# A change to a kernel

A Trainium2 kernel in raw Bass. Each change is traced through the code before it is run; then its result is given, and at the end why.

## The inputs

From the reference program:

~~~python
kernel_name = 'mk_sandwich_d1_jaxref_r8_f4ca7e'
~~~

The reference program's inputs, by name, type and shape:

~~~text
L0_attn_x: float32 [8, 512, 128]
L0_attn_w_q: float32 [16, 64, 128]
L0_attn_w_k: float32 [16, 64, 128]
L0_attn_w_v: float32 [16, 64, 128]
L0_attn_w_o: float32 [1024, 128]
L0_ffn_wqkv: float32 [2, 128, 1536]
L0_ffn_q_scale: float32 [2, 64]
L0_ffn_k_scale: float32 [2, 64]
L0_ffn_wo: float32 [2, 512, 128]
L0_ffn_ln_g: float32 [2, 128]
L0_ffn_ln_b: float32 [2, 128]
L0_ffn_w1: float32 [2, 128, 682]
L0_ffn_b1: float32 [2, 682]
L0_ffn_w2: float32 [2, 341, 128]
L0_ffn_b2: float32 [2, 128]
~~~

## The kernel

This version passes the check below. Parts that the changes do not touch are left out, as marked.

~~~python
from contextlib import ExitStack
import numpy as np
import concourse.bass as bass
from concourse import mybir
F32 = mybir.dt.float32
F32R = mybir.dt.float32r
F16 = mybir.dt.float16
BF16 = mybir.dt.bfloat16
ALU = mybir.AluOpType
ACT = mybir.ActivationFunctionType
AX = mybir.AxisListType
P = 128
BATCH, T, C = 8, 512, 128
NT = T // P
# ... lines 15 to 17 left out
LH, LD = 8, 64
LPAIRS = LH // 2
INNER = LH * LD
# ... lines 21 to 23 left out
EPS = 1e-5
MASKED = -1e30
SW = [P * (j + 1) for j in range(NT)]
SO = [sum(SW[:j]) for j in range(NT)]
SCORES = sum(SW)
# ... lines 29 to 35 stand in the diff
    def at(self, it, n):
        if isinstance(it, tuple):
            l, b = it
            return l * (BATCH * self.per + self.over) + b * self.per + (n + self.credit)
        return it * self.per + (n + self.credit)
class Steps:
    def __init__(self, eng, raised):
        self.eng, self.raised, self.n, self.it = eng, raised, 0, 0
    def start(self, it):
        self.it, self.n = it, 0
    def did(self, ins):
        ins.then_inc(self.raised.sem, 1)
        self.n += 1
    def settle(self):
        self.eng.wait_ge(self.raised.sem, self.raised.at(self.it, self.n))
    def end(self):
        assert self.n == self.raised.per, (self.n, self.raised.per)
def sandwich(nc, x, w_q, w_k, w_v, w_o, wqkv, q_scale, k_scale, wo, ln_g, ln_b, w1, b1, w2, b2,
             ident_c, causal_c, band_c, rope_cos_c, rope_sin_c, out):
    ctx = ExitStack()
    with ctx:
# ... lines 57 to 60 left out
        def sig(name, per, credit=0, over=0):
            return Signal(nc, ctx, name, per, credit, over)
        bank = [ctx.enter_context(nc.psum_tensor(f"bank{i}", [P, 512], F32)) for i in range(6)]
        wide = ctx.enter_context(nc.psum_tensor("wide", [P, 1024], F32))
        ypart = bank[3]
        x1 = sb("x1", [P, (BATCH + 1) * NT, C])
        xf = sb("xf", [P, (BATCH + 1) * NT, C])
# ... lines 68 to 80 left out
        wol = [sb(f"wol_{s}", [P, LPAIRS, C], F32R) for s in ("hi", "lo")]
# ... lines 82 to 107 left out
        xs = xh
        sq, rot_a, rot_b, qk0 = (work[:, 2 * INNER * n:2 * INNER * (n + 1)] for n in range(4))
        qk1 = sb("qk1", [P, 2 * INNER])
        qk = (qk0, qk1)
        ssq = sb("ssq", [P, 2 * LH])
# ... lines 113 to 116 left out
        vb = [v[:, :, :].rearrange("p t (a c n) -> p (t a) c n", a=2, c=LPAIRS) for v in vv]
# ... lines 118 to 123 left out
        ot = [mid[n][:, :].rearrange("p (c t) -> p c t", c=LPAIRS) for n in range(2)]
# ... lines 125 to 133 left out
        n_step = sig("n_step", 2 * NT)
        a_step = sig("a_step", 2 * NT * 2 + NT + PAIRS + 1)
        a_left = sig("a_left", NT, NT)
        xh_ready, xt_ps, xt_hi, xt_lo = sig("xh_ready", NT), sig("xt_ps", 1), sig("xt_hi", 1), sig("xt_lo", 1)
        v_ps, v_hi, v_lo = sig("v_ps", 8), sig("v_hi", 8), sig("v_lo", 8)
        z_ps, z_hi, z_lo = sig("z_ps", H), sig("z_hi", H), sig("z_lo", H)
        s_ps, s_max, s_exp = sig("scores_ps", H * NT), sig("scores_max", H * NT), sig("probs_ready", H * NT, H * NT)
        pt_ps, pt_hi, pt_lo = sig("pt_ps", 3 * H), sig("pt_hi", 3 * H), sig("pt_lo", 3 * H, 3 * H)
# ... lines 142 to 159 stand in the diff
        c_step = sig("c_step", NT * 2)
        chs, chs_dma, chn = sig("chs", 1), sig("chs_dma", 32), sig("chn", NT, NT)
        ct_ps, ct_hi, ct_lo = sig("ct_ps", 1), sig("ct_hi", 1), sig("ct_lo", 1)
        cg_ps, ca_ps, cgel, cu = sig("cg_ps", 3), sig("ca_ps", 3), sig("cgel", 3), sig("cu", 3, 3)
        cu_hi, cu_lo = sig("cu_hi", 3), sig("cu_lo", 3)
        co_ps, co_sb, co_back, cx = sig("co_ps", 1), sig("co_sb", 1), sig("co_back", 1), sig("cx", 1, 1)
        d_step, d_out = sig("d_step", 3 * NT), sig("d_out", 1)
        n_root = sig("n_var", 1), sig("n_rstd", 1)
        a_root = sig("a_var", 2), sig("a_rstd", 2)
        c_root = sig("c_var", 1), sig("c_rstd", 1)
        d_root = sig("d_var", 1), sig("d_rstd", 1)
        def hold(eng, semaphore, value):
            eng.wait_ge(semaphore, value)
            eng.sem_inc(held, 1)
# ... lines 174 to 176 left out
        def layer_norm(dve, steps, src, root, it, k, dst, last):
            for j in range(NT):
                steps.did(dve.bn_stats(stats[:, j, :], src(j)))
            hold(dve, steps.raised.sem, steps.raised.at(steps.it, steps.n))
# ... lines 181 to 183 left out
            dve.tensor_scalar(vare[:, :], mv[:, :, 1], EPS, None, ALU.add).then_inc(root[0].sem, 1)
# ... lines 185 to 195 left out
        def three(pe, acc, left, right, start=True, stop=True):
            pe.matmul(acc, left[0], right[0], start=start, stop=False)
            pe.matmul(acc, left[0], right[1], start=False, stop=False)
            return pe.matmul(acc, left[1], right[0], start=False, stop=stop)
        def cut(pair, f):
            return [f(t) for t in pair]
# ... lines 202 to 212 left out
        def _(sp):
            sp.dma_start(ident[:, :], ident_c).then_inc(s_const, 16)
            sp.dma_start(raw_q, w_q.rearrange("h d c -> d h c")).then_inc(s_weights, 16)
            sp.dma_start(raw_k, w_k.rearrange("h d c -> d h c")).then_inc(s_weights, 16)
            sp.dma_start(raw_v, w_v.rearrange("(g a) d c -> (a d) g c", a=2)).then_inc(s_weights, 16)
            sp.dma_start(raw_o, w_o.rearrange("(g p) c -> p g c", p=P)).then_inc(s_weights, 16)
            sp.dma_start(raw_causal, causal_c).then_inc(s_const, 16)
            sp.dma_start(raw_band, band_c).then_inc(s_const, 16)
            sp.dma_start(x1[:, 0:BATCH * NT, :], x.rearrange("b (j p) c -> p (b j) c", p=P)).then_inc(s_x, 16)
            sp.dma_start(rope[:, 0, :, :, :], rope_cos_c.rearrange("(j p) a d -> p j a d", p=P)).then_inc(s_const, 16)
            sp.dma_start(rope[:, 1, :, :, :], rope_sin_c.rearrange("(j p) a d -> p j a d", p=P)).then_inc(s_const, 16)
            barrier(sp, 1)
            barrier(sp, 2)
            with sp.Fori(0, DEPTH) as l:
                def layer(w, pattern="o a b -> (o a) b", **kw):
                    return w[bass.ds(l, 1)].rearrange(pattern, **kw)
                sp.dma_start(raw_qkv, layer(wqkv)).then_inc(s_lw, 16)
                sp.dma_start(raw_wo, layer(wo, "o (g p) c -> p (o g) c", p=P)).then_inc(s_lw, 16)
                sp.dma_start(raw_w1, layer(w1)).then_inc(s_lw, 16)
                for n, (r0, rows) in enumerate(HC):
                    sp.dma_start(raw_w2[0:rows, n, :], layer(w2)[r0:r0 + rows, :]).then_inc(s_lw, 16)
                for n, v in enumerate((ln_g, ln_b, b2)):
                    sp.dma_start(cols[:, n:n + 1], layer(v, "o (c k) -> (o c) k", k=1)).then_inc(s_lw, 16)
                for n in range(6):
                    r0, rows = HC[n % 3]
                    r0 += HID * (n // 3)
                    sp.dma_start(cols[0:rows, 3 + n:4 + n],
                                 layer(b1, "o (c k) -> (o c) k", k=1)[r0:r0 + rows, :]).then_inc(s_lw, 16)
                for n, v in enumerate((q_scale, k_scale)):
                    row = v[bass.ds(l, 1), :]
                    sp.dma_start(qks[:, 0, n, :], row.to_broadcast([P, LD])).then_inc(s_lw, 16)
# ... lines 244 to 249 stand in the diff
                    sp.wait_ge(chn.sem, chn.at(it, 0))
                    sp.dma_start(hs[1:P, :, C // 2:], xf[0:P - 1, bass.ds(b * NT, NT), C // 2:]).then_inc(chs_dma.sem, 16)
                    sp.dma_start(hs[0:1, 1:NT, C // 2:], xf[P - 1:P, bass.ds(b * NT, NT - 1), C // 2:]).then_inc(chs_dma.sem, 16)
                barrier(sp, l * 3 + 5)
            with sp.Fori(0, BATCH) as b:
                sp.wait_ge(d_out.sem, d_out.at(b, 1))
                sp.dma_start(out[bass.ds(b, 1)].rearrange("o (j p) c -> p (o j) c", p=P),
                             x1[:, bass.ds(b * NT, NT), :]).then_inc(s_out, 16)
            sp.wait_ge(s_out, 16 * BATCH)
        @block.gpsimd
        def _(pool):
            pool.memset(hs[0:1, 0:1, C // 2:], 0.0).then_inc(pre_pool, 1)
            pool.memset(mhalf[:, :], -0.5).then_inc(pre_pool, 1)
            pool.sem_inc(p_step.sem, p_step.credit)
            for t in (x1, xf):
                pool.memset(t[:, BATCH * NT:, :], 0.0).then_inc(pre_pool, 1)
# ... lines 266 to 272 left out
            with pool.Fori(0, DEPTH) as l:
                for t in kt:
                    z = t[:, :, :, :].bitcast(F32)
                    pool.memset(z[0:DK, :, 1, :], 0.0).then_inc(pre_pool, 1)
                    pool.memset(z[DK:P, :, 0, :], 0.0).then_inc(pre_pool, 1)
                for t in xt:
                    pool.memset(t[DK:P, 0:1].bitcast(F32), 0.0).then_inc(pre_pool, 1)
                for t in vb:
# ... lines 281 to 320 stand in the diff
                    pool.wait_ge(chn.sem, chn.at(it, 0))
                    pool.tensor_copy(hs[:, :, 0:C // 2], xf[:, bass.ds(b * NT, NT), 0:C // 2]).then_inc(chs.sem, 1)
                    inverse_root(pool, c_root, it, 0)
                    for n in range(3):
                        rows = HC[n][1]
# ... lines 326 to 329 left out
            with pool.Fori(0, BATCH) as b:
                inverse_root(pool, d_root, b, 0)
        @block.scalar
        def _(act):
# ... lines 334 to 404 left out
            def b_exp(it, j, p):
                q = j * LPAIRS + p
                act.wait_ge(bmax.sem, bmax.at(it, q + 1))
                m0 = 1 if j % NT == 0 else 0
                w = LD * (3 - m0)
                for e in range(2):
                    act.activation(lprob[:, q % 2, m0:3, e, :],
                                   bank[q % 2][:, e * w:(e + 1) * w].rearrange("p (m n) -> p m n", n=LD), ACT.Exp,
                                   bias=lneg[:, q % 4, e:e + 1],
# ... lines 414 to 426 stand in the diff
                vp = bank[4][:, :].rearrange("p (c e n) -> p c e n", c=LPAIRS, e=2)
                for r in range(2):
                    for e in range(2):
                        copy(vb[0][DK * e:DK * e + DK, 2 * (j % NT) + r, :, DK * e:DK * e + DK],
                             vp[DK * r:DK * r + DK, :, e, :]).then_inc(bv_hi.sem, 1)
            def b_qt(it, j):
                act.wait_ge(bqt_ps.sem, bqt_ps.at(it, j + 1))
                copy(qt[0][:, j % 2, :, :].rearrange("p c n -> p (c n)"), wide[:, 0:512]).then_inc(bqt_hi.sem, 1)
                for e in range(2):
                    copy(kt[0][DK * e:DK * e + DK, :, e, P * (j % NT):P * (j % NT) + P],
                         wide[DK * e:DK * e + DK, 512:1024].rearrange("p (c n) -> p c n", c=LPAIRS)).then_inc(bqt_hi.sem, 1)
            def b_ot(it, j):
                act.wait_ge(bot_ps.sem, bot_ps.at(it, j + 1))
                copy(ot[0][:, :, P * j:P * j + P], bank[5][:, :].rearrange("p (c n) -> p c n", c=LPAIRS)).then_inc(bot_hi.sem, 1)
            act.sem_inc(bexp.sem, bexp.credit)
            with act.Fori(0, DEPTH) as l:
                act.wait_ge(s_lw, (l + 1) * 16 * 21)
                copy(wl[0][:, :], raw_qkv).then_inc(lay_act, 1)
                copy(wol[0][:, :, :], raw_wo).then_inc(lay_act, 1)
# ... lines 446 to 448 left out
                copy(w1l[0][:, :], w1g[:, :]).then_inc(lay_act, 1)
                barrier(act, l * 3 + 3)
                def b_xt(it, b):
                    act.wait_ge(bxt_ps.sem, bxt_ps.at(it, b + 1))
# ... lines 453 to 484 stand in the diff
                with act.Fori(0, BATCH) as b:
                    it = l * BATCH + b
                    act.wait_ge(ct_ps.sem, ct_ps.at(it, 1))
                    copy(xt[0][:, :], bank[5][:, :]).then_inc(ct_hi.sem, 1)
                    def c_uhi(n):
                        rows = HC[n][1]
                        act.wait_ge(cu.sem, cu.at(it, n + 1))
# ... lines 492 to 504 left out
        def _(dve):
# ... lines 506 to 556 left out
            def ahead(b):
                nsteps = Steps(dve, n_step)
                nsteps.start(b)
                layer_norm(dve, nsteps, lambda j: x1[:, bass.ds(b * NT + j, 1), :].rearrange("p o c -> p (o c)"),
                           n_root, b, 0, lambda j: xh[:, j, :], xh_ready)
                nsteps.end()
            dve.sem_inc(a_left.sem, a_left.credit)
            steps = Steps(dve, a_step)
# ... lines 565 to 568 left out
            with dve.Fori(0, BATCH) as b:
# ... lines 570 to 604 left out
                hold(dve, a_back.sem, a_back.at(b, 1))
# ... lines 606 to 609 left out
                hold(dve, steps.raised.sem, steps.raised.at(steps.it, steps.n))
                layer_norm(dve, steps, tile_of(x1), a_root, b, 1, tile_of(xf), None)
                steps.settle()
                steps.end()
            barrier(dve, 2)
            half = LD // 2
            def b_rot(it, j, part):
                src = wide[:, :].rearrange("p (a h d) -> p a h d", a=2, h=LH)
                ra = rot_a[:, :].rearrange("p (a h d) -> p a h d", a=2, h=LH)
                rb = rot_b[:, :].rearrange("p (a h d) -> p a h d", a=2, h=LH)
                def table(f, lo, hi):
# ... lines 621 to 627 stand in the diff
                                      ALU.mult).then_inc(r_step.sem, 1)
# ... lines 629 to 634 stand in the diff
                dve.wait_ge(bs_ps.sem, bs_ps.at(it, q + 1))
                dve.tensor_reduce(lneg[:, q % 4, :], bank[q % 2][:, 0:2 * w].rearrange("p (e n) -> p e n", e=2),
# ... lines 637 to 643 stand in the diff
            def b_v(it, j):
                dve.wait_ge(bv_hi.sem, bv_hi.at(it, 4 * j + 4))
                vp = bank[4][:, :].rearrange("p (c e n) -> p c e n", c=LPAIRS, e=2)
                for r in range(2):
                    for e in range(2):
                        v = [t[DK * e:DK * e + DK, 2 * (j % NT) + r, :, DK * e:DK * e + DK] for t in vb]
                        low(v[1], vp[DK * r:DK * r + DK, :, e, :], v[0]).then_inc(bv_lo.sem, 1)
            def b_qt(it, j):
                dve.wait_ge(bqt_hi.sem, bqt_hi.at(it, 3 * j + 3))
                q = [t[:, j % 2, :, :].rearrange("p c n -> p (c n)") for t in qt]
                low(q[1], wide[:, 0:512], q[0]).then_inc(bqt_lo.sem, 1)
                for e in range(2):
                    k = [t[DK * e:DK * e + DK, :, e, P * (j % NT):P * (j % NT) + P] for t in kt]
                    low(k[1], wide[DK * e:DK * e + DK, 512:1024].rearrange("p (c n) -> p c n", c=LPAIRS), k[0]).then_inc(bqt_lo.sem, 1)
            def b_ot(it, j):
                dve.wait_ge(bot_hi.sem, bot_hi.at(it, j + 1))
                o = [t[:, :, P * j:P * j + P] for t in ot]
                low(o[1], bank[5][:, :].rearrange("p (c n) -> p c n", c=LPAIRS), o[0]).then_inc(bot_lo.sem, 1)
            def b_norm(it, j, steps):
                dve.wait_ge(by_ps.sem, by_ps.at(it, j + 1))
                steps.did(dve.reciprocal(linv[:, :], lsum[:, j % 2, :]))
                steps.settle()
# ... lines 666 to 672 stand in the diff
                dve.wait_ge(s_lw, (l + 1) * 16 * 21)
                dve.tensor_scalar(w1g[:, :], raw_w1, cols[:, 0:1], None, ALU.mult).then_inc(lay_dve, 1)
                n = 1
                for f in range(2):
# ... lines 677 to 679 left out
                for k, (full, pair) in enumerate(((raw_qkv, cut(wl, lambda t: t[:, :])),
                                                  (raw_wo, cut(wol, lambda t: t[:, :, :])),
                                                  (raw_w2[:, 0:2, :], cut(w2l, lambda t: t[:, 0:2, :])),
# ... lines 683 to 688 left out
                for c0, r in ((0, P), (2, HC[2][1])):
                    w = 2 if c0 == 0 else 1
                    dve.tensor_tensor(b1f[0:r, :].rearrange("p (a c) -> p a c", a=2)[:, :, c0:c0 + w],
                                      bank[0][0:r, 0:6].rearrange("p (a c) -> p a c", a=2)[:, :, c0:c0 + w],
                                      cols[0:r, 3:9].rearrange("p (a c) -> p a c", a=2)[:, :, c0:c0 + w],
                                      ALU.add).then_inc(lay_dve, 1)
                    n += 1
                assert n == 16
                barrier(dve, l * 3 + 3)
                def b_xt(it, b):
                    dve.wait_ge(bh_hi.sem, bh_hi.at(it, 2 * b + 2))
# ... lines 700 to 736 stand in the diff
                barrier(dve, l * 3 + 4)
                with dve.Fori(0, BATCH) as b:
                    it = l * BATCH + b
                    csteps.start(it)
                    here = bass.ds(b * NT, NT)
                    dve.wait_ge(chs.sem, chs.at(it, 1))
                    hold(dve, chs_dma.sem, chs_dma.at(it, 32))
                    layer_norm(dve, csteps, lambda j: hs[:, j, :], c_root, it, 0, lambda j: xh[:, j, :], chn)
# ... lines 745 to 747 left out
                    for n in range(3):
# ... lines 749 to 753 left out
                        dve.scalar_tensor_tensor(ugl[0:rows, n % 2, :], bank[2 + n % 2][0:rows, :], b1f[0:rows, n:n + 1],
                                                 gel[0:rows, n % 2, :], ALU.add, ALU.mult).then_inc(cu.sem, 1)
                    dve.wait_ge(co_back.sem, co_back.at(it, 1))
                    dve.tensor_tensor(xf[:, here, :], bank[5][:, :].rearrange("p (j c) -> p j c", j=NT),
                                      xf[:, here, :], ALU.add).then_inc(cx.sem, 1)
                barrier(dve, l * 3 + 5)
            with dve.Fori(0, BATCH) as b:
# ... lines 761 to 766 left out
                dve.tensor_tensor(x1[:, here, :], x1[:, here, :], xh[:, :, :], ALU.add).then_inc(d_out.sem, 1)
                dve.wait_ge(d_out.sem, d_out.at(b, 1))
        @block.tensor
        def _(pe):
            pe.wait_ge(s_const, 80)
            pe.wait_ge(s_weights, 64)
            for n in range(4):
                for k in range(4):
                    h = 4 * n + k
                    mm = pe.matmul(bank[n][:, P * k:P * k + P], raw_q[:, h, :], raw_k[:, h, :], start=True, stop=True)
                mm.then_inc(pre_pe, 1)
            for n in range(2):
                for k in range(4):
                    mm = pe.transpose(bank[4 + n][:, P * k:P * k + P], raw_v[:, 4 * n + k, :], ident[:, :])
# ... lines 781 to 797 left out
            def a_turn(b, h, g):
# ... lines 799 to 801 left out
                for k, (i, j) in enumerate(TG[g]):
                    mm = pe.transpose(bank[3 + n % 2][:, P * k:P * k + P],
                                      prob[:, h % 2, SO[j] + P * i:SO[j] + P * i + P], ident[:, :])
                mm.then_inc(pt_ps.sem, 1)
            def a_pv(b, h):
# ... lines 807 to 809 left out
                for j in range(NT):
                    for i in range(j + 1):
                        at = TO[(i, j)]
                        acc = wide[:, 256 * (h % 2) + DK * j:256 * (h % 2) + DK * j + DK]
                        mm = three(pe, acc, cut(pt, lambda t: t[:, h % 2, at:at + P]),
# ... lines 815 to 817 left out
            def a_yturn(b, p, first_free):
                pe.wait_ge(*first_free)
                pe.wait_ge(y_norm.sem, y_norm.at(b, p + 1))
                for j in range(NT):
                    mm = pe.transpose(bank[5][:, P * j:P * j + P],
                                      ysb[:, p % 2, j, :, :].rearrange("p e n -> p (e n)"), ident[:, :])
                mm.then_inc(yt_ps.sem, 1)
            def a_out(b, p):
                pe.wait_ge(yt_lo.sem, yt_lo.at(b, p + 1))
                mm = three(pe, wide[:, 512:1024], cut(wog, lambda t: t[:, p, :]), cut(yt, lambda t: t[:, :]),
# ... lines 828 to 830 left out
            def a_xt(b):
                pe.wait_ge(xh_ready.sem, xh_ready.at(b, NT))
                for j in range(NT):
                    mm = pe.transpose(bank[5][:, P * j:P * j + P], xh[:, j, :], ident[:, :])
                mm.then_inc(xt_ps.sem, 1)
            def a_v(b, groups):
                for g in groups:
# ... lines 838 to 842 left out
                    three(pe, bank[g % 3][:, :], cut(xt, lambda t: t[:, P * i:P * i + P]),
                          cut(wv, lambda t: t[:, n0:n0 + 512])).then_inc(v_ps.sem, 1)
# ... lines 845 to 847 left out
            with pe.Fori(0, BATCH) as b:
# ... lines 849 to 883 left out
                pe.wait_ge(z_lo.sem, z_lo.at(b + 1, 1))
                for j in range(NT):
                    mm = pe.transpose(bank[5][:, P * j:P * j + P], tail[:, P * j:P * j + P], ident[:, :])
                mm.then_inc(a_back.sem, 1)
# ... lines 888 to 894 stand in the diff
                for n in range(2):
                    mm = three(pe, wide[:, 512 * n:512 * n + 512], h, cut(wl, lambda t: t[:, 512 * n:512 * n + 512]))
                mm.then_inc(bqk_ps.sem, 1)
            def b_v(it, j):
                h = cut(xt, lambda t: t[:, P * (j % NT):P * (j % NT) + P])
                pe.wait_ge(bv_lo.sem, bv_lo.at(it, 4 * (j - 1) + 4))
                three(pe, bank[4][:, :], h, cut(wl, lambda t: t[:, 1024:1536])).then_inc(bv_ps.sem, 1)
            def b_turn(it, j):
                pe.wait_ge(bqk.sem, bqk.at(it, j + 1))
                pe.wait_ge(brot.sem, brot.at(it, j + 2))
                for n in range(8):
                    mm = pe.transpose(wide[:, P * n:P * n + P], qk[j % 2][:, P * n:P * n + P], ident[:, :])
                mm.then_inc(bqt_ps.sem, 1)
            def b_scores(it, j, p):
                q = j * LPAIRS + p
                if p == 0:
                    pe.wait_ge(bqt_lo.sem, bqt_lo.at(it, 3 * j + 3))
                pe.wait_ge(bexp.sem, bexp.at(it, 2 * q - 2))
                k0, w = (0, P) if j % NT == 0 else (P * (j % NT) - WINDOW, P + WINDOW)
                acc = bank[q % 2][:, 0:2 * w].rearrange("p (e n) -> p e n", e=2)
                three(pe, acc, cut(qt, lambda t: t[:, j % 2, p, :]), cut(kt, lambda t: t[:, p, :, k0:k0 + w]), stop=False)
# ... lines 916 to 922 stand in the diff
                    mm = pe.transpose(bank[2][:, P * m:P * m + P],
                                      lprob[:, q % 2, m, :, :].rearrange("p e n -> p (e n)"), ident[:, :])
# ... lines 925 to 946 stand in the diff
            with pe.Fori(0, DEPTH) as l:
                pe.wait_ge(s_lw, (l + 1) * 16 * 21)
                for n in range(6):
                    r0, rows = HC[n % 3]
                    r0 += HID * (n // 3)
                    mm = pe.matmul(bank[0][0:rows, n:n + 1], raw_w1[:, r0:r0 + rows], cols[:, 1:2], start=True, stop=True)
# ... lines 953 to 963 stand in the diff
                b_v(first, 0)
# ... lines 965 to 1004 stand in the diff
                    mm.then_inc(bo_back.sem, 1)
                barrier(pe, l * 3 + 4)
                with pe.Fori(0, BATCH) as b:
                    it = l * BATCH + b
                    pe.wait_ge(chn.sem, chn.at(it, NT))
                    pe.wait_ge(cx.sem, cx.at(it, 0))
                    for j in range(NT):
                        mm = pe.transpose(bank[5][:, P * j:P * j + P], xh[:, j, :], ident[:, :])
                    mm.then_inc(ct_ps.sem, 1)
                    pe.wait_ge(ct_lo.sem, ct_lo.at(it, 1))
                    for n in range(3):
                        r0, rows = HC[n]
                        if n == 2:
                            pe.wait_ge(cu.sem, cu.at(it, 1))
                        for a, s in ((HID, cg_ps), (0, ca_ps)):
                            acc = bank[(0 if a else 2) + n % 2][0:rows, :]
                            three(pe, acc, cut(w1l, lambda t: t[:, a + r0:a + r0 + rows]),
                                  cut(xt, lambda t: t[:, :])).then_inc(s.sem, 1)
                    for n in range(3):
                        rows = HC[n][1]
                        pe.wait_ge(cu_lo.sem, cu_lo.at(it, n + 1))
                        mm = three(pe, bank[4][:, :], cut(w2l, lambda t: t[0:rows, n, :]),
                                   cut(ut, lambda t: t[0:rows, n, :]), start=n == 0, stop=n == 2)
                    mm.then_inc(co_ps.sem, 1)
                    pe.wait_ge(co_sb.sem, co_sb.at(it, 1))
                    for j in range(NT):
                        mm = pe.transpose(bank[5][:, P * j:P * j + P], tail[:, P * j:P * j + P], ident[:, :])
                    mm.then_inc(co_back.sem, 1)
# ... lines 1033 to 1040 left out
    both = lambda a: np.concatenate([a, a], axis=-1)
# ... lines 1042 to 1067 left out
~~~

## The check

Each version is built for the chip and then run in the instruction-level simulator with its race detector on. The run must end, and the outputs must be finite and agree with the reference within bounds. A version can fail by a data race, a semaphore race, a deadlock, NaN or inf, wrong values, a read of memory that it has not written, or a refusal by the build. The simulator fills memory that was never written with NaN and refuses most reads of bytes that still belong to an earlier tile.

## Change 1, to the kernel above

~~~diff
--- before.py
+++ after.py
@@ -29,7 +29,8 @@
 TG = [[(0, 0), (0, 1), (1, 1), (0, 2)], [(1, 2), (2, 2), (0, 3), (1, 3)], [(2, 3), (3, 3)]]
 TG_NEEDS = [max(j for _, j in blks) for blks in TG]
 TO = {blk: 512 * g + P * n for g, blks in enumerate(TG) for n, blk in enumerate(blks)}
-POOL_STEPS = 9
+POOL_STEPS = 5
+AHEAD = 3
 class Signal:
     def __init__(self, nc, ctx, name, per, credit=0, over=0):
         self.sem, self.per, self.credit, self.over = ctx.enter_context(nc.semaphore(name)), per, credit, over
@@ -142,18 +143,19 @@
         y_ps, y_norm = sig("y_ps", PAIRS), sig("y_norm", PAIRS, PAIRS)
         yt_ps, yt_hi, yt_lo = sig("yt_ps", PAIRS), sig("yt_hi", PAIRS), sig("yt_lo", PAIRS)
         a_ps, a_sb, a_back = sig("a_ps", 1), sig("a_sb", 1), sig("a_back", 1)
-        r_step = sig("r_step", 2 * NT, over=4)
+        r_step = sig("r_step", 2 * NT, over=7)
         o_step = sig("o_step", NT)
-        p_step = sig("p_step", POOL_STEPS * NT, 1, over=2 * POOL_STEPS)
-        bxs, bxt_ps = sig("bxs", 1, over=1), sig("bxt_ps", 1, over=1)
+        p_step = sig("p_step", POOL_STEPS * NT, POOL_STEPS, over=3 * POOL_STEPS)
+        bxs, bxt_ps = sig("bxs", 16, over=16), sig("bxt_ps", 1, over=1)
         bh_hi, bh_lo = sig("bh_hi", 2, over=2), sig("bh_lo", 2, over=2)
-        bqk_ps, bv_ps, bsq = sig("bqk_ps", NT, over=2), sig("bv_ps", NT, over=2), sig("bsq", NT, over=2)
-        brot, bqk = sig("brot", NT, over=2), sig("bqk", NT, over=2)
-        bqt_ps, bqt_hi = sig("bqt_ps", NT, over=1), sig("bqt_hi", 3 * NT, over=3)
-        bqt_lo = sig("bqt_lo", 3 * NT, over=3)
-        bv_hi, bv_lo = sig("bv_hi", 4 * NT, over=8), sig("bv_lo", 4 * NT, 4, over=8)
-        bs_ps, bmax, bexp = sig("bs_ps", 16, over=1), sig("bmax", 16, over=1), sig("bexp", 32, 4, over=2)
-        bpt_ps, bpt_hi, bpt_lo = sig("bpt_ps", 16), sig("bpt_hi", 16), sig("bpt_lo", 16, 1)
+        bqk_ps, bv_ps, bsq = sig("bqk_ps", NT, over=4), sig("bv_ps", NT, over=3), sig("bsq", NT, over=4)
+        bssq = sig("bssq", NT, 1, over=3)
+        brot, bqk = sig("brot", NT, over=3), sig("bqk", NT, over=3)
+        bqt_ps, bqt_hi = sig("bqt_ps", NT, over=2), sig("bqt_hi", 3 * NT, over=6)
+        bqt_lo = sig("bqt_lo", 3 * NT, over=6)
+        bv_hi, bv_lo = sig("bv_hi", 4 * NT, over=12), sig("bv_lo", 4 * NT, 4, over=12)
+        bs_ps, bmax, bexp = sig("bs_ps", 16, over=4), sig("bmax", 16, over=4), sig("bexp", 32, 4, over=8)
+        bpt_ps, bpt_hi, bpt_lo = sig("bpt_ps", 16, over=3), sig("bpt_hi", 16, over=3), sig("bpt_lo", 16, 1, over=3)
         by_ps, by_norm = sig("by_ps", NT), sig("by_norm", NT, NT)
         bot_ps, bot_hi, bot_lo = sig("bot_ps", NT), sig("bot_hi", NT), sig("bot_lo", NT)
         bo_ps, bo_sb, bo_back, bx = sig("bo_ps", 1), sig("bo_sb", 1), sig("bo_back", 1), sig("bx", 1, 1)
@@ -244,6 +246,10 @@
                     sp.dma_start(qks[:, 1, n, 0:LD // 2], row[:, LD // 2:].to_broadcast([P, LD // 2])).then_inc(s_lw, 16)
                     sp.dma_start(qks[:, 1, n, LD // 2:], row[:, 0:LD // 2].to_broadcast([P, LD // 2])).then_inc(s_lw, 16)
                 barrier(sp, l * 3 + 3)
+                sp.dma_start(xs[:, :, :], xf[:, 0:NT, :]).then_inc(bxs.sem, 16)
+                with sp.Fori(0, BATCH) as b:
+                    sp.wait_ge(bxt_ps.sem, bxt_ps.at((l, b), 1))
+                    sp.dma_start(xs[:, :, :], xf[:, bass.ds(b * NT + NT, NT), :]).then_inc(bxs.sem, 16)
                 barrier(sp, l * 3 + 4)
                 with sp.Fori(0, BATCH) as b:
                     it = l * BATCH + b
@@ -281,40 +287,32 @@
                     pool.memset(t[0:DK, :, :, DK:P], 0.0).then_inc(pre_pool, 1)
                     pool.memset(t[DK:P, :, :, 0:DK], 0.0).then_inc(pre_pool, 1)
                 barrier(pool, l * 3 + 3)
-                def ahead(b):
-                    pool.tensor_copy(xs[:, :, :], xf[:, bass.ds(b * NT, NT), :]).then_inc(bxs.sem, 1)
                 def turn_qk(it, j):
                     steps = Steps(pool, p_step)
                     steps.start(it)
                     steps.n = POOL_STEPS * j
                     pool.wait_ge(bsq.sem, bsq.at(it, j + 1))
-                    w = LD // 2
                     squares = sq.rearrange("p (h d) -> p h d", d=LD)
-                    while w:
-                        dst = squares[:, :, 0:w] if w > 1 else ssq[:, :, None]
-                        steps.did(pool.tensor_tensor(dst, squares[:, :, 0:w], squares[:, :, w:2 * w], ALU.add))
-                        if w > 1:
+                    for w in (LD // 2, LD // 4):
+                        steps.did(pool.tensor_tensor(squares[:, :, 0:w], squares[:, :, 0:w], squares[:, :, w:2 * w], ALU.add))
+                        if w == LD // 2:
                             steps.settle()
-                        else:
-                            hold(pool, steps.raised.sem, steps.raised.at(steps.it, steps.n))
-                        w //= 2
+                    pool.wait_ge(brot.sem, brot.at(it, j + 1))
+                    steps.did(pool.tensor_tensor(qk[j % 2][:, :], rot_a[:, :], rot_b[:, :], ALU.add))
+                    hold(pool, bssq.sem, bssq.at(it, j + 1))
                     steps.did(pool.tensor_scalar(ssqc[:, :], ssq[:, :], 1e-24, None, ALU.max))
                     steps.settle()
                     steps.did(pool.tensor_tensor(rnorm[:, :], ssqc[:, :], mhalf[:, :], ALU.pow))
-                    pool.wait_ge(brot.sem, brot.at(it, j + 1))
-                    steps.did(pool.tensor_tensor(qk[j % 2][:, :], rot_a[:, :], rot_b[:, :], ALU.add))
                     steps.settle()
                     assert steps.n == POOL_STEPS * (j + 1)
                     v = qk[j % 2][:, :].rearrange("p (h d) -> p h d", d=LD)
                     pool.tensor_tensor(v, v, rnorm[:, :, None].to_broadcast([P, 2 * LH, LD]),
                                        ALU.mult).then_inc(bqk.sem, 1)
-                ahead(0)
-                for j in range(2):
+                for j in range(3):
                     turn_qk((l, 0), j)
                 with pool.Fori(0, BATCH) as b:
-                    ahead(b + 1)
-                    for j in range(NT):
-                        turn_qk((l, b), j + 2)
+                    for j in range(3, 3 + NT):
+                        turn_qk((l, b), j)
                 barrier(pool, l * 3 + 4)
                 with pool.Fori(0, BATCH) as b:
                     it = l * BATCH + b
@@ -414,13 +412,13 @@
                                    accum_out=lsum[:, j % 2, 2 * p + e:2 * p + e + 1]).then_inc(bexp.sem, 1)
             def b_pt(it, j, p):
                 q = j * LPAIRS + p
-                m0 = 1 if j == 0 else 0
+                m0 = 1 if j % NT == 0 else 0
                 act.wait_ge(bpt_ps.sem, bpt_ps.at(it, q + 1))
                 copy(lpt[0][:, q % 2, m0:3, :].rearrange("p m n -> p (m n)"),
                      bank[2][:, m0 * P:3 * P]).then_inc(bpt_hi.sem, 1)
             def b_sq(it, j):
                 act.wait_ge(bqk_ps.sem, bqk_ps.at(it, j + 1))
-                act.wait_ge(p_step.sem, p_step.at(it, POOL_STEPS * j))
+                act.wait_ge(bssq.sem, bssq.at(it, j))
                 act.activation(sq[:, :], wide[:, :], ACT.Square).then_inc(bsq.sem, 1)
             def b_v(it, j):
                 act.wait_ge(bv_ps.sem, bv_ps.at(it, j + 1))
@@ -453,32 +451,35 @@
                     copy(xt[0][0:DK, :], bank[5][0:DK, :]).then_inc(bh_hi.sem, 1)
                     copy(xt[0][DK:P, 1:T], bank[5][DK:P, 0:T - 1]).then_inc(bh_hi.sem, 1)
                 first = (l, 0)
+                def slot(it, j, p):
+                    b_pt(it, j, p)
+                    b_exp(it, *divmod(j * LPAIRS + p + 1, LPAIRS))
+                    if p == 0:
+                        b_v(it, j + 2)
+                    if p == 1:
+                        if j == NT:
+                            b_ot(it, NT - 1)
+                        b_qt(it, j + 1)
+                        if j == 1:
+                            b_xt(it, 1)
+                    if p == 2:
+                        if 1 <= j < NT:
+                            b_ot(it, j - 1)
+                        b_sq(it, j + 3)
                 b_xt(first, 0)
                 b_sq(first, 0)
                 b_v(first, 0)
                 b_sq(first, 1)
                 b_v(first, 1)
                 b_qt(first, 0)
+                b_sq(first, 2)
                 b_exp(first, 0, 0)
+                for n in range(AHEAD):
+                    slot(first, *divmod(n, LPAIRS))
                 with act.Fori(0, BATCH) as b:
                     it = (l, b)
-                    for j in range(NT):
-                        b_pt(it, j, 0)
-                        b_exp(it, j, 1)
-                        b_sq(it, j + 2)
-                        b_pt(it, j, 1)
-                        b_exp(it, j, 2)
-                        if j:
-                            b_ot(it, j - 1)
-                        b_v(it, j + 2)
-                        b_pt(it, j, 2)
-                        b_exp(it, j, 3)
-                        b_qt(it, j + 1)
-                        if j == 1:
-                            b_xt(it, 1)
-                        b_pt(it, j, 3)
-                        b_exp(it, j + 1, 0)
-                    b_ot(it, NT - 1)
+                    for n in range(AHEAD, AHEAD + NT * LPAIRS):
+                        slot(it, *divmod(n, LPAIRS))
                     act.wait_ge(bo_ps.sem, bo_ps.at(it, 1))
                     copy(tail[:, :], bank[5][:, :]).then_inc(bo_sb.sem, 1)
                 barrier(act, l * 3 + 4)
@@ -621,7 +622,7 @@
                     return ropes[:, f, j % NT, :, None, lo:hi].to_broadcast([P, 2, LH, hi - lo])
                 if part == 0:
                     dve.wait_ge(bsq.sem, bsq.at(it, j + 1))
-                    dve.wait_ge(p_step.sem, p_step.at(it, POOL_STEPS * j))
+                    dve.wait_ge(p_step.sem, p_step.at(it, POOL_STEPS * j - 2))
                     dve.tensor_tensor(ra, src, table(0, 0, LD), ALU.mult).then_inc(r_step.sem, 1)
                 else:
                     dve.tensor_tensor(rb[:, :, :, 0:half], src[:, :, :, half:LD], table(1, 0, half),
@@ -629,6 +630,10 @@
                     dve.wait_ge(r_step.sem, r_step.at(it, 2 * j + 2))
                     dve.tensor_tensor(rb[:, :, :, half:LD], src[:, :, :, 0:half], table(1, half, LD),
                                       ALU.mult).then_inc(brot.sem, 1)
+            def b_ssq(it, j):
+                dve.wait_ge(p_step.sem, p_step.at(it, POOL_STEPS * j + 2))
+                squares = sq.rearrange("p (h d) -> p h d", d=LD)
+                dve.tensor_reduce(ssq[:, :], squares[:, :, 0:LD // 4], AX.X, ALU.add).then_inc(bssq.sem, 1)
             def b_max(it, j, p):
                 q = j * LPAIRS + p
                 w = P if j % NT == 0 else P + WINDOW
@@ -637,7 +642,7 @@
                                   AX.X, ALU.max, negate=True).then_inc(bmax.sem, 1)
             def b_pt(it, j, p):
                 q = j * LPAIRS + p
-                m0 = 1 if j == 0 else 0
+                m0 = 1 if j % NT == 0 else 0
                 dve.wait_ge(bpt_hi.sem, bpt_hi.at(it, q + 1))
                 v = [t[:, q % 2, m0:3, :].rearrange("p m n -> p (m n)") for t in lpt]
                 low(v[1], bank[2][:, m0 * P:3 * P], v[0]).then_inc(bpt_lo.sem, 1)
@@ -666,7 +671,7 @@
                 dve.tensor_tensor(osb[:, j % 2, :].rearrange("p (h d) -> p h d", d=LD),
                                   ypart[:, :].rearrange("p (h d) -> p h d", d=LD),
                                   linv[:, :, None].to_broadcast([P, LH, LD]), ALU.mult).then_inc(by_norm.sem, 1)
-            for s in (bv_lo, bpt_lo, by_norm, bx, chn, cu, cx):
+            for s in (bssq, bv_lo, bpt_lo, by_norm, bx, chn, cu, cx):
                 dve.sem_inc(s.sem, s.credit)
             bsteps, csteps, dsteps = Steps(dve, o_step), Steps(dve, c_step), Steps(dve, d_step)
             with dve.Fori(0, DEPTH) as l:
@@ -700,37 +705,45 @@
                     low(xt[1][0:DK, :], bank[5][0:DK, :], xt[0][0:DK, :]).then_inc(bh_lo.sem, 1)
                     low(xt[1][DK:P, 1:T], bank[5][DK:P, 0:T - 1], xt[0][DK:P, 1:T]).then_inc(bh_lo.sem, 1)
                 first = (l, 0)
+                def slot(it, j, p):
+                    b_max(it, *divmod(j * LPAIRS + p + 1, LPAIRS))
+                    b_pt(it, j, p)
+                    if p == 0:
+                        if j:
+                            b_norm(it, j - 1, bsteps)
+                        b_ssq(it, j + 2)
+                        b_v(it, j + 2)
+                    if p == 1:
+                        if j == NT:
+                            b_ot(it, NT - 1)
+                        b_qt(it, j + 1)
+                        if j == 1:
+                            b_xt(it, 1)
+                    if p == 2:
+                        if 1 <= j < NT:
+                            b_ot(it, j - 1)
+                        b_rot(it, j + 3, 0)
+                    if p == 3:
+                        b_rot(it, j + 3, 1)
                 b_xt(first, 0)
                 for j in range(2):
                     b_rot(first, j, 0)
                     b_rot(first, j, 1)
                     b_v(first, j)
+                    b_ssq(first, j)
                 b_qt(first, 0)
+                b_rot(first, 2, 0)
+                b_rot(first, 2, 1)
                 b_max(first, 0, 0)
+                for n in range(AHEAD):
+                    slot(first, *divmod(n, LPAIRS))
                 with dve.Fori(0, BATCH) as b:
                     it = (l, b)
                     bsteps.start(it)
                     here = bass.ds(b * NT, NT)
-                    for j in range(NT):
-                        b_max(it, j, 1)
-                        b_pt(it, j, 0)
-                        b_rot(it, j + 2, 0)
-                        b_max(it, j, 2)
-                        b_pt(it, j, 1)
-                        if j:
-                            b_ot(it, j - 1)
-                        b_rot(it, j + 2, 1)
-                        b_max(it, j, 3)
-                        b_pt(it, j, 2)
-                        b_v(it, j + 2)
-                        b_qt(it, j + 1)
-                        if j == 1:
-                            b_xt(it, 1)
-                        b_pt(it, j, 3)
-                        b_max(it, j + 1, 0)
-                        b_norm(it, j, bsteps)
+                    for n in range(AHEAD, AHEAD + NT * LPAIRS):
+                        slot(it, *divmod(n, LPAIRS))
                     bsteps.end()
-                    b_ot(it, NT - 1)
                     dve.wait_ge(bo_back.sem, bo_back.at(it, 1))
                     dve.tensor_tensor(xf[:, here, :], bank[5][:, :].rearrange("p (j c) -> p j c", j=NT),
                                       xf[:, here, :], ALU.add).then_inc(bx.sem, 1)
@@ -888,7 +901,7 @@
             barrier(pe, 2)
             def b_qk(it, j):
                 h = cut(xt, lambda t: t[:, P * (j % NT):P * (j % NT) + P])
-                if isinstance(it[1], int) and j == 1:
+                if j == 1:
                     pe.wait_ge(brot.sem, brot.at(it, 1))
                 elif j >= 2:
                     pe.wait_ge(bqt_lo.sem, bqt_lo.at(it, 3 * (j - 1)))
@@ -916,7 +929,7 @@
                 pe.matmul(acc, ident16[:, :], band[:, :, P + WINDOW - w:], start=False, stop=True).then_inc(bs_ps.sem, 1)
             def b_pt(it, j, p):
                 q = j * LPAIRS + p
-                m0 = 1 if j == 0 else 0
+                m0 = 1 if j % NT == 0 else 0
                 pe.wait_ge(bexp.sem, bexp.at(it, 2 * q + 2))
                 pe.wait_ge(bpt_lo.sem, bpt_lo.at(it, q))
                 for m in range(m0, 3):
@@ -925,22 +938,20 @@
                 mm.then_inc(bpt_ps.sem, 1)
             def b_pv(it, j, p):
                 q = j * LPAIRS + p
-                m0 = 1 if j == 0 else 0
+                m0 = 1 if j % NT == 0 else 0
                 pe.wait_ge(bpt_lo.sem, bpt_lo.at(it, q + 1))
                 pe.wait_ge(bv_lo.sem, bv_lo.at(it, 4 * j + 4))
                 if p == 0:
                     pe.wait_ge(by_norm.sem, by_norm.at(it, j))
                 for m in range(m0, 3):
                     mm = three(pe, ypart[:, P * p:P * p + P], cut(lpt, lambda t: t[:, q % 2, m, :]),
-                               cut(vb, lambda t: t[:, 2 * j - 1 + m, p, :]), start=m == m0, stop=m == 2)
+                               cut(vb, lambda t: t[:, 2 * (j % NT) - 1 + m, p, :]), start=m == m0, stop=m == 2)
                 if p == LPAIRS - 1:
                     mm.then_inc(by_ps.sem, 1)
             def b_ot(it, j):
                 pe.wait_ge(by_norm.sem, by_norm.at(it, j + 1))
                 if j:
                     pe.wait_ge(bot_lo.sem, bot_lo.at(it, j))
-                if j == 1:
-                    pe.wait_ge(bh_lo.sem, bh_lo.at(it, 4))
                 for n in range(LPAIRS):
                     mm = pe.transpose(bank[5][:, P * n:P * n + P], osb[:, j % 2, P * n:P * n + P], ident[:, :])
                 mm.then_inc(bot_ps.sem, 1)
@@ -953,11 +964,40 @@
                 mm.then_inc(lay_pe, 1)
                 barrier(pe, l * 3 + 3)
                 def b_xt(it, b):
-                    pe.wait_ge(bxs.sem, bxs.at(it, b + 1))
+                    hold(pe, bxs.sem, bxs.at(it, 16 * b + 16))
                     for j in range(NT):
                         mm = pe.transpose(bank[5][:, P * j:P * j + P], xs[:, j, :], ident[:, :])
                     mm.then_inc(bxt_ps.sem, 1)
                 first = (l, 0)
+                def slot(it, j, p):
+                    b_scores(it, *divmod(j * LPAIRS + p + 1, LPAIRS))
+                    b_pt(it, j, p)
+                    if p == 0:
+                        if j:
+                            b_pv(it, j - 1, LPAIRS - 1)
+                        if j == 1:
+                            pe.wait_ge(bx.sem, bx.at(it, 0))
+                            b_xt(it, 1)
+                        b_v(it, j + 2)
+                        b_turn(it, j + 1)
+                    if p == 1:
+                        if j >= 2:
+                            b_ot(it, j - 1)
+                        b_pv(it, j, 0)
+                    if p == 2:
+                        if j == NT:
+                            pe.wait_ge(bot_lo.sem, bot_lo.at(it, NT))
+                            for n in range(LPAIRS):
+                                mm = three(pe, bank[5][:, :], cut(wol, lambda t: t[:, n, :]), cut(ot, lambda t: t[:, n, :]),
+                                           start=n == 0, stop=n == LPAIRS - 1)
+                            mm.then_inc(bo_ps.sem, 1)
+                        if j == 1:
+                            pe.wait_ge(bh_lo.sem, bh_lo.at(it, 4))
+                            b_ot(it, 0)
+                        b_pv(it, j, 1)
+                        b_qk(it, j + 3)
+                    if p == 3:
+                        b_pv(it, j, 2)
                 b_xt(first, 0)
                 pe.wait_ge(bh_lo.sem, bh_lo.at(first, 2))
                 b_qk(first, 0)
@@ -965,40 +1005,14 @@
                 b_qk(first, 1)
                 b_v(first, 1)
                 b_turn(first, 0)
+                b_qk(first, 2)
                 b_scores(first, 0, 0)
+                for n in range(AHEAD):
+                    slot(first, *divmod(n, LPAIRS))
                 with pe.Fori(0, BATCH) as b:
                     it = (l, b)
-                    for j in range(NT):
-                        b_pt(it, j, 0)
-                        b_scores(it, j, 1)
-                        if j == 2:
-                            pe.wait_ge(bh_lo.sem, bh_lo.at(it, 4))
-                        b_qk(it, j + 2)
-                        b_pt(it, j, 1)
-                        b_scores(it, j, 2)
-                        b_pv(it, j, 0)
-                        if j:
-                            if j == 1:
-                                pe.wait_ge(bx.sem, bx.at((l, b), 0))
-                            b_ot(it, j - 1)
-                        b_v(it, j + 2)
-                        b_pt(it, j, 2)
-                        b_scores(it, j, 3)
-                        b_pv(it, j, 1)
-                        b_turn(it, j + 1)
-                        if j == 1:
-                            pe.wait_ge(bot_lo.sem, bot_lo.at(it, 1))
-                            b_xt(it, 1)
-                        b_pt(it, j, 3)
-                        b_pv(it, j, 2)
-                        b_scores(it, j + 1, 0)
-                        b_pv(it, j, 3)
-                    b_ot(it, NT - 1)
-                    pe.wait_ge(bot_lo.sem, bot_lo.at(it, NT))
-                    for n in range(LPAIRS):
-                        mm = three(pe, bank[5][:, :], cut(wol, lambda t: t[:, n, :]), cut(ot, lambda t: t[:, n, :]),
-                                   start=n == 0, stop=n == LPAIRS - 1)
-                    mm.then_inc(bo_ps.sem, 1)
+                    for n in range(AHEAD, AHEAD + NT * LPAIRS):
+                        slot(it, *divmod(n, LPAIRS))
                     pe.wait_ge(bo_sb.sem, bo_sb.at(it, 1))
                     for j in range(NT):
                         mm = pe.transpose(bank[5][:, P * j:P * j + P], tail[:, P * j:P * j + P], ident[:, :])
~~~

### Trace

1. Hunks in order.
- Constants: `POOL_STEPS` 9→5, new `AHEAD = 3`.
- Signals: new `over`/`credit` for the phase B semaphores, `bxs` now 16 per block, new `bssq`.
- SP: DMAs `xf`→`xs`, replacing the pool copy.
- Pool: two folding adds on `sq`, then the `qk` add, then `ssqc`, `rnorm`, multiply; three turns before the loop.
- ACT: `b_pt` uses `j % NT`, `b_sq` waits `bssq`, new `slot`.
- DVE: `b_rot` waits `POOL_STEPS * j - 2`, new `b_ssq`, credit for `bssq`, new `slot`.
- PE: `b_qk` condition, `j % NT` in `b_pt`/`b_pv`, `b_ot` loses its `bh_lo` wait, `b_xt` holds on `bxs`, new `slot`. Banks 0, 1, 2, 3, 4, 5 and `wide` are affected.

2. Do the `over` values match what runs before the loop? Prologue slots are n=0,1,2, all j=0.
- PE: qk 0,1,2, then slot 2 gives qk 3: 4. v 0,1,2: 3. turn 0,1: 2, so `bqt_hi`/`bqt_lo` are 6. Scores 0..3: 4, so `bexp` is 8. pt 0..2: 3.
- ACT/DVE: sq 0..3: 4. `bv_hi`/`bv_lo`: 12. ssq 0..2: 3. rot 0,1,2 complete plus rot(3,0): `brot` 3, `r_step` 7.
- Pool: three turns, `bqk` 3 and `p_step` 15.
- `bxs` 16, `bxt_ps` 1, `bh` 2.

All agree with the declarations.

3. Does one iteration add exactly `per`? n runs 3..18, giving four of each p. Scores, max and pt total 16; qk 4..7, v 3..6, turn 2..5, ssq 3..6, rot(3,1)..rot(7,0) total four each, with `r_step` 8. `b_norm` runs at n=4,8,12,16 for j=0..3, so `bsteps.end()` sees 4. `by_ps` is raised at those same slots and needs no `over`. Pool runs j=3..6, 20 steps. Block b's j=4 has the same count as block b+1's j=0, and parities j%2 and q%2 survive because NT and 16 are even.

4. Are the pool steps numbered as others assume? Step 1 is w=32 (settled), 2 is w=16, 3 is the `qk` add, 4 `ssqc`, 5 `rnorm`. `b_ssq` waits `POOL_STEPS * j + 2`, so both folds are complete; the remaining sum is over columns 0:16, its `LD // 4`. Step 3 may be in flight behind step 2, but GpSimd's queue is strict FIFO with per-core FIFO, and an instruction signals only when all eight cores finish. `b_rot` waits 5(j-1)+3: turn j-1 has read `rot_a` and `rot_b`. That count is right.

5. Could `sq` or `ssq` be overwritten early? `b_sq(j)` waits `bssq.at(it, j)`, which is ssq(j-1) done; that followed both folds of turn j-1. `b_ssq(j)` waits 5j+2, which includes step 4 of turn j-1, the reader of `ssq`. The initial `bssq` credit of 1 is raised by DVE. The operand `squares[:, :, 0:16]` is [P,16,16] to `ssq` [P,16], SBUF on DVE, legal.

6. `qk[j % 2]` is now written before the norm. Has turn(j-2) on PE read it? Pool waits `bsq(j)`, which needs `bqk_ps(j)`, and `b_qk(j)` waits `bqt_lo.at(it, 3*(j-1))`, that is qt(j-2) finished. The old reader is therefore done. The multiply follows a settle at 5, covering step 3 too.

7. `wide` alternates qk, turn. Prologue: qk0, qk1 (after `brot` 1), turn0 (after `brot` 2), qk2 (after `bqt_lo` 3). Slot (j,0) runs turn(j+1) waiting `brot.at(it, j+3)`, the rot(j+2) second half from DVE slot (j-1,3). Slot (j,2) runs qk(j+3) waiting 3(j+2). For iteration 0, turn(2) at n=4 waits `brot` 4, provided by rot(3,1) at n=3. No overlap of banks.

8. `xs` through DMA. SP issues block 0, then for each b waits `bxt_ps.at((l, b), 1)` = 9l+b+1 and fetches block b+1. The last is rows 32..35, the zeroed spare block, inside (BATCH+1)*NT = 36. PE holds for 16b+32 on `b_xt(it, 1)`, the full count of the (b+2)th DMA. Only one DMA on `bxs` is in flight, so partial counts cannot mix. DVE writes `xf[b]`, a different block; block b+1 is written only after PE has consumed its copy. DMA destination dtype is on a left-out line (`xh`); PE already transposes it with the F32 `ident`.

9. The new `xt` is transposed before v(3) of the old block at n=4. Does ACT overwrite `xt[0]` while v(3) reads it? ACT at n=4 does `b_v(it, 3)`, waiting `bv_ps` for that matmul, and only at n=5 `b_xt`. DVE waits `bh_hi`. qk(3) was consumed in an earlier slot by sq(3). Then PE waits `bh_lo` 4 at n=6 before ot(0) and qk(4); v(4) is at n=8.

10. Bank 5: xt at n=4 after `bx.at(it, 0)` (previous residual read); ot(0) n=6 after `bh_lo`; ot(1) n=9, ot(2) n=13, ot(3) n=17, each after `bot_lo.at(it, j)`; projection n=18 after `bot_lo` 4; final transposes after `bo_sb`. The removed wait in `b_ot` is now in the slot.

11. Softmax chain: PE slot n does scores(n+1), waiting exp(n-1), then pt(n), waiting exp(n), then pv(n-1). ACT pt(n) waits `bpt_ps(n)`, queued on PE after pv(n-2), the last reader of `lpt[q%2]`; PE matmuls complete in order. `lprob` is rewritten by exp(n+1) after pt(n-1). `vb`: v(j+2) at (j,0) follows pv(j-1,3), so v(4) replaces tiles 0,1 only after pv(1,3) read tile 1. pv(4,0) with m0=1 reads tiles 0 and 1. `ypart` at pv(4,0) waits `by_norm` 4. `lsum`: exp(j+2,0) waits a max queued after norm(j). `osb` is reused after ot(j).

12. Deadlock search. ACT prologue sq1 needs ssq0; DVE before it needs v0's `bv_hi`, which ACT issues before sq1. sq2 needs ssq1, before DVE's qt0. DVE ssq1 needs turn 0 whole and two steps of turn 1: turn 0 needs ssq0 and rot0, turn 1 needs sq1, all earlier. In a middle slot (2,2): PE qk5 needs DVE qt3 from (2,1); ACT sq5 needs ssq4 from (2,0); DVE rot(5,0) needs pool step 3 of turn 4, which needs rot4 from (1,3). Last slot 18: PE needs `bot_lo` 4 from slot 17, whose ot(3) needs norm(3) from slot 16. Every edge points backward.

13. Layer end. Extra sq(7), rot(7,0) and pool turn 6 precede barrier 4; the barrier body is left out. Phase C's matmul-side work depends on `chn`, which needs DVE and pool root work queued after those leftovers. Next layer's totals include them. The spare block stays zero; `ssqc` clamps at 1e-24, so no infinity.

14. Weighing: no fault found. The riskiest new access is the DMA into `xs` beside PE's transposes; it is closed by `sp.wait_ge(bxt_ps.sem, bxt_ps.at((l, b), 1))` and `hold(pe, bxs.sem, bxs.at(it, 16 * b + 16))`. The forecast is that the version passes, with residual risk in unseen aliases and the barrier.

Verdict before the run: it passes the check (chance of passing: 84 in 100).

### Result

The version passed the check.

## Why change 1 passed

A near version failed with a data race:

~~~text
PsumBankConflict: PSUM bank conflict (core 0): PE WRITE(bank5) and the earlier Activation READ(bank5) both use PSUM bank 5, partitions 0-31, and nothing orders them: the earlier instruction is Activation instruction #1245 and engine PE is only synchronized with Activation instructions through #1241.
Prior Instruction I-1452 : ACT Activation wait:S[bxt_ps]>=R[Activation_tmp_1449] out=[dt.float32r@xt_hi_set:[[512, 64], [1, 512]]] in=[dt.float32@bank5_set:[[512, 64], [1, 512]], 0, 1, 0] func=ActivationFunctionType.Copy  update:S[bh_hi]++1
[cut]
~~~

From that version to this one:

~~~diff
--- before.py
+++ after.py
@@ -146,10 +146,10 @@
         r_step = sig("r_step", 2 * NT, over=7)
         o_step = sig("o_step", NT)
-        p_step = sig("p_step", POOL_STEPS * NT, POOL_STEPS, over=4 * POOL_STEPS)
+        p_step = sig("p_step", POOL_STEPS * NT, POOL_STEPS, over=3 * POOL_STEPS)
         bxs, bxt_ps = sig("bxs", 16, over=16), sig("bxt_ps", 1, over=1)
         bh_hi, bh_lo = sig("bh_hi", 2, over=2), sig("bh_lo", 2, over=2)
         bqk_ps, bv_ps, bsq = sig("bqk_ps", NT, over=4), sig("bv_ps", NT, over=3), sig("bsq", NT, over=4)
         bssq = sig("bssq", NT, 1, over=3)
-        brot, bqk = sig("brot", NT, over=3), sig("bqk", NT, over=4)
+        brot, bqk = sig("brot", NT, over=3), sig("bqk", NT, over=3)
         bqt_ps, bqt_hi = sig("bqt_ps", NT, over=2), sig("bqt_hi", 3 * NT, over=6)
         bqt_lo = sig("bqt_lo", 3 * NT, over=6)
@@ -309,8 +309,8 @@
                     pool.tensor_tensor(v, v, rnorm[:, :, None].to_broadcast([P, 2 * LH, LD]),
                                        ALU.mult).then_inc(bqk.sem, 1)
-                for j in range(4):
+                for j in range(3):
                     turn_qk((l, 0), j)
                 with pool.Fori(0, BATCH) as b:
-                    for j in range(4, 4 + NT):
+                    for j in range(3, 3 + NT):
                         turn_qk((l, b), j)
                 barrier(pool, l * 3 + 4)
@@ -953,6 +953,4 @@
                 if j:
                     pe.wait_ge(bot_lo.sem, bot_lo.at(it, j))
-                if j == 1:
-                    pe.wait_ge(bh_lo.sem, bh_lo.at(it, 4))
                 for n in range(LPAIRS):
                     mm = pe.transpose(bank[5][:, P * n:P * n + P], osb[:, j % 2, P * n:P * n + P], ident[:, :])
@@ -995,6 +993,6 @@
                             mm.then_inc(bo_ps.sem, 1)
                         if j == 1:
+                            pe.wait_ge(bh_lo.sem, bh_lo.at(it, 4))
                             b_ot(it, 0)
-                            pe.wait_ge(bh_lo.sem, bh_lo.at(it, 4))
                         b_pv(it, j, 1)
                         b_qk(it, j + 3)
~~~

The easiest place to break is bank 5 between `b_xt(it, 1)` at n=4 and `b_ot(it, 0)` at n=6. ACT copies the `b_xt` transposes into `xt[0]` in its slot n=5, DVE takes the low part there too, and PE then writes the `osb` transposes into the same bank. What closes it is `pe.wait_ge(bh_lo.sem, bh_lo.at(it, 4))` printed before `b_ot(it, 0)`: DVE's low copies wait for `bh_hi`, so `bh_lo` covers both engines' reads.

In the near version `b_ot` held that wait only under `if j == 1`, and the slot placed its other copy after `b_ot(it, 0)`. Nothing else covers the gap: the latest ACT result PE needs at n=6 before those transposes is exp(6), which `b_pt` waits for. ACT issues exp(6) before its `b_qt` and `b_xt` copies. The message fits: a PE write to bank 5 against I-1452, which waits on `bxt_ps`, writes `xt_hi` and raises `bh_hi`. PE is synchronized only through #1241, short of #1245. The PE instruction is not named; it is likely the first transpose of `b_ot(it, 0)`. The rule, one bank and quadrant for one engine at a time unless ordered, comes from the message and the Trainium skill's PSUM page.

On a chip. No chip run of this version is shown, and a pass in the simulator leaves that open.

The trace in hindsight. The forecast was right. Step 10 decided it: "ot(0) n=6 after `bh_lo`", with the wait missing from `b_ot` found in the slot. Step 8 has one wrong number: "PE holds for 16b+32" is true only for l=0. With `per` 16 and `over` 16 the value is 144l+16b+32, and the conclusion stands. The other slot numbers and counts recount correctly. Step 13 rested on the left-out barrier body and step 8 partly on the left-out `xh` line; the pass settles both for the simulator only. Step 14 ranked the `xs` DMA as the riskiest access, while the near version broke at bank 5.

To carry over. When a software pipeline is re-slotted and a wait moves out of a helper, check that it stands before the next write of the PSUM bank whose readers it covers. Also check which of the reader's instructions the other waits reach: a wait on an earlier ACT result does not cover later ACT copies.
